# Start-up constants of the cross-attention phase and the Pool engine's wait for them

A Trainium2 kernel in raw Bass, reviewed for correctness before it was run.

## The reference

~~~python
import numpy as np
import jax
import jax.numpy as jnp
def _softmax(x, axis=-1):
    return jax.nn.softmax(x, axis=axis)
def _gelu(x):
    return jax.nn.gelu(x, approximate=True)
def _silu(x):
    return jax.nn.silu(x)
def _sigmoid(x):
    return jax.nn.sigmoid(x)
def _layernorm(x, axis=-1, eps=1e-05):
    m = jnp.mean(x, axis=axis, keepdims=True)
    v = jnp.var(x, axis=axis, keepdims=True)
    return (x - m) / jnp.sqrt(v + eps)
def _scatter_add(tgt, idx, src, axis=0):
    return tgt.at[idx].add(src)
def _segment_sum(src, seg, n):
    return jax.ops.segment_sum(src, seg, n)
kernel_name = 'mk_decoder_postln_d1_seqx_r2_d645f7'
def setup_inputs(seed: int=0):
    np.random.seed(seed)
    _w = jnp.asarray
    def _rec_inputs():
        import jax
        import jax.numpy as jnp
        _rk = jax.random.key(seed)
        x = -0.003407 + 1.001 * jax.random.normal(jax.random.fold_in(_rk, 1), (32, 100, 512), jnp.float32)
        _lenS = 100 - jax.random.randint(jax.random.fold_in(_rk, 7), (32,), 0, max(1, 100 // 4) + 1, jnp.int32)
        _lenS2 = 722 - jax.random.randint(jax.random.fold_in(_rk, 8), (32,), 0, max(1, 722 // 4) + 1, jnp.int32)
        _ctx_1024P = jax.random.normal(jax.random.fold_in(_rk, 11), (32, 16, 512), jnp.float32)
        _ctx_1024c = jax.random.dirichlet(jax.random.fold_in(_rk, 511), 0.3 * jnp.ones((16,), jnp.float32), (32, 722))
        _ctx_1024t = jnp.einsum('bsk,bkd->bsd', _ctx_1024c, _ctx_1024P)
        _ctx_1024t = _ctx_1024t * jax.lax.rsqrt(jnp.mean(jnp.square(_ctx_1024t)) + 1e-12) * 0.953939
        ctx_1024 = -5.72187e-05 + 0.999849 * (_ctx_1024t + 0.3 * jax.random.normal(jax.random.fold_in(_rk, 611), (32, 722, 512), jnp.float32))
        return (x, ctx_1024)
    x, ctx_1024 = _rec_inputs()
    def _L0_attn_setup():
        import jax, jax.numpy as jnp
        import numpy as np
        B, N, D_IN, D_OUT, H = (2, 1024, 512, 512, 16)
        HEAD_DIM = D_OUT // H
        key = jax.random.key(seed)
        ks = jax.random.split(key, 8)
        s = 0.02
        return {'x': jax.random.normal(ks[0], (B, N, D_IN), dtype=jnp.float32), 'Wq': jax.random.normal(ks[1], (D_IN, D_OUT), dtype=jnp.float32) * s, 'Wk': jax.random.normal(ks[2], (D_IN, D_OUT), dtype=jnp.float32) * s, 'Wv': jax.random.normal(ks[3], (D_IN, D_OUT), dtype=jnp.float32) * s, 'Wo': jax.random.normal(ks[4], (D_OUT, D_OUT), dtype=jnp.float32) * s, 'bo': jnp.zeros((D_OUT,), dtype=jnp.float32), 'w': jax.random.uniform(ks[5], (H,), dtype=jnp.float32), 'v': jax.random.uniform(ks[6], (H,), dtype=jnp.float32)}
    _L0_attn_all = _L0_attn_setup()
    _L0_attn_in = {k: v for k, v in _L0_attn_all.items() if k in ('Wq', 'Wk', 'Wv', 'Wo', 'bo', 'w', 'v')}
    del _L0_attn_all
    def _L0_xattn_setup():
        import jax, jax.numpy as jnp
        import numpy as np
        import math
        HIDDEN = 512
        HEADS = 16
        HEAD_DIM = HIDDEN // HEADS
        B, LQ, LK = (8, 16, 4096)
        key = jax.random.key(seed)
        ks = jax.random.split(key, 8)
        s = 1.0 / math.sqrt(HIDDEN)
        return {'query': jax.random.normal(ks[0], (B, LQ, HIDDEN), jnp.float32), 'key': jax.random.normal(ks[1], (B, LK, HIDDEN), jnp.float32), 'value': jax.random.normal(ks[2], (B, LK, HIDDEN), jnp.float32), 'Wq': jax.random.normal(ks[3], (HIDDEN, HIDDEN), jnp.float32) * s, 'bq': jnp.zeros((HIDDEN,), jnp.float32), 'Wk': jax.random.normal(ks[4], (HIDDEN, HIDDEN), jnp.float32) * s, 'bk': jnp.zeros((HIDDEN,), jnp.float32), 'Wv': jax.random.normal(ks[5], (HIDDEN, HIDDEN), jnp.float32) * s, 'bv': jnp.zeros((HIDDEN,), jnp.float32), 'Wo': jax.random.normal(ks[6], (HIDDEN, HIDDEN), jnp.float32) * s, 'bo': jnp.zeros((HIDDEN,), jnp.float32)}
    _L0_xattn_all = _L0_xattn_setup()
    _L0_xattn_in = {k: v for k, v in _L0_xattn_all.items() if k in ('Wq', 'bq', 'Wk', 'bk', 'Wv', 'bv', 'Wo', 'bo')}
    del _L0_xattn_all
    def _L0_ffn_setup():
        import jax, jax.numpy as jnp
        import numpy as np
        DIM = 512
        HIDDEN = 1536
        SCALE = 1.0 / 127.0
        def _dequant(w_int, dtype):
            return w_int.astype(dtype) * jnp.asarray(SCALE, dtype)
        key = jax.random.key(seed)
        k_x, k_g, k_u, k_d = jax.random.split(key, 4)
        x = jax.random.normal(k_x, (4, 1024, DIM), dtype=jnp.float32)
        w_gate = jax.random.randint(k_g, (HIDDEN, DIM), -127, 128, dtype=jnp.int32)
        w_up = jax.random.randint(k_u, (HIDDEN, DIM), -127, 128, dtype=jnp.int32)
        w_down = jax.random.randint(k_d, (DIM, HIDDEN), -127, 128, dtype=jnp.int32)
        return {'x': x, 'w_gate': w_gate, 'w_up': w_up, 'w_down': w_down}
    _L0_ffn_all = _L0_ffn_setup()
    _L0_ffn_in = {k: v for k, v in _L0_ffn_all.items() if k in ('w_gate', 'w_up', 'w_down')}
    del _L0_ffn_all
    return {'x': x, 'ctx_1024': ctx_1024, 'L0_attn_Wq': _L0_attn_in['Wq'], 'L0_attn_Wk': _L0_attn_in['Wk'], 'L0_attn_Wv': _L0_attn_in['Wv'], 'L0_attn_Wo': _L0_attn_in['Wo'], 'L0_attn_bo': _L0_attn_in['bo'], 'L0_attn_w': _L0_attn_in['w'], 'L0_attn_v': _L0_attn_in['v'], 'L0_xattn_Wq': _L0_xattn_in['Wq'], 'L0_xattn_bq': _L0_xattn_in['bq'], 'L0_xattn_Wk': _L0_xattn_in['Wk'], 'L0_xattn_bk': _L0_xattn_in['bk'], 'L0_xattn_Wv': _L0_xattn_in['Wv'], 'L0_xattn_bv': _L0_xattn_in['bv'], 'L0_xattn_Wo': _L0_xattn_in['Wo'], 'L0_xattn_bo': _L0_xattn_in['bo'], 'L0_ffn_w_gate': _L0_ffn_in['w_gate'], 'L0_ffn_w_up': _L0_ffn_in['w_up'], 'L0_ffn_w_down': _L0_ffn_in['w_down']}
def reference(x, ctx_1024, L0_attn_Wq, L0_attn_Wk, L0_attn_Wv, L0_attn_Wo, L0_attn_bo, L0_attn_w, L0_attn_v, L0_xattn_Wq, L0_xattn_bq, L0_xattn_Wk, L0_xattn_bk, L0_xattn_Wv, L0_xattn_bv, L0_xattn_Wo, L0_xattn_bo, L0_ffn_w_gate, L0_ffn_w_up, L0_ffn_w_down):
    import jax
    import jax.numpy as jnp
    def _L0_attn_ref(x, Wq, Wk, Wv, Wo, bo, w, v):
        import jax, jax.numpy as jnp
        import numpy as np
        B, N, D_IN, D_OUT, H = (2, 1024, 512, 512, 16)
        HEAD_DIM = D_OUT // H
        b, n, _ = x.shape
        h = w.shape[0]
        hd = Wq.shape[1] // h
        def proj(W):
            return (x @ W).reshape(b, n, h, hd).transpose(0, 2, 1, 3)
        q, k, val = (proj(Wq), proj(Wk), proj(Wv))
        pos = jnp.arange(n)
        R = jnp.abs(pos[:, None] - pos[None, :]).astype(x.dtype)
        wv = w[:, None, None]
        vv = v[:, None, None]
        R_hat = (1.0 + jnp.exp(vv)) / (1.0 + jnp.exp(vv - wv * R))
        scores = jax.nn.relu(jnp.einsum('bhqd,bhkd->bhqk', q, k)) * R_hat[None]
        causal = jnp.triu(jnp.ones((n, n), dtype=bool), k=1)
        scores = jnp.where(causal[None, None], -jnp.inf, scores)
        attn = jax.nn.softmax(scores / np.sqrt(hd).astype(x.dtype), axis=-1)
        ctx = jnp.einsum('bhqk,bhkd->bhqd', attn, val)
        ctx = ctx.transpose(0, 2, 1, 3).reshape(b, n, h * hd)
        return ctx @ Wo + bo
    def _L0_xattn_ref(query, key, value, Wq, bq, Wk, bk, Wv, bv, Wo, bo):
        import jax, jax.numpy as jnp
        import numpy as np
        import math
        HIDDEN = 512
        HEADS = 16
        HEAD_DIM = HIDDEN // HEADS
        B, LQ, LK = (8, 16, 4096)
        b, lq, _ = query.shape
        lk = key.shape[1]
        q = (query @ Wq.T + bq).reshape(b, lq, HEADS, HEAD_DIM)
        k = (key @ Wk.T + bk).reshape(b, lk, HEADS, HEAD_DIM)
        v = (value @ Wv.T + bv).reshape(b, lk, HEADS, HEAD_DIM)
        scale = 1.0 / math.sqrt(HEAD_DIM)
        scores = jnp.einsum('bqhd,bkhd->bhqk', q * scale, k)
        probs = jax.nn.softmax(scores, axis=-1)
        attn = jnp.einsum('bhqk,bkhd->bqhd', probs, v).reshape(b, lq, HIDDEN)
        return attn @ Wo.T + bo
    def _L0_ffn_ref(x, w_gate, w_up, w_down):
        import jax, jax.numpy as jnp
        import numpy as np
        DIM = 512
        HIDDEN = 1536
        SCALE = 1.0 / 127.0
        def _dequant(w_int, dtype):
            return w_int.astype(dtype) * jnp.asarray(SCALE, dtype)
        wg = _dequant(w_gate, x.dtype)
        wu = _dequant(w_up, x.dtype)
        wd = _dequant(w_down, x.dtype)
        gate = jnp.einsum('bsd,hd->bsh', x, wg)
        up = jnp.einsum('bsd,hd->bsh', x, wu)
        h = jax.nn.silu(gate) * up
        return jnp.einsum('bsh,dh->bsd', h, wd)
    x = _layernorm(x + _L0_attn_ref(x, L0_attn_Wq, L0_attn_Wk, L0_attn_Wv, L0_attn_Wo, L0_attn_bo, L0_attn_w, L0_attn_v), axis=-1)
    x = _layernorm(x + _L0_xattn_ref(x, ctx_1024, ctx_1024, L0_xattn_Wq, L0_xattn_bq, L0_xattn_Wk, L0_xattn_bk, L0_xattn_Wv, L0_xattn_bv, L0_xattn_Wo, L0_xattn_bo), axis=-1)
    x = _layernorm(x + _L0_ffn_ref(x, L0_ffn_w_gate, L0_ffn_w_up, L0_ffn_w_down), axis=-1)
    return x
_drawn_inputs = setup_inputs
def setup_inputs(seed=0):
    import zlib
    import numpy as np
    out = dict(_drawn_inputs(seed))
    spreads = {'L0_attn_bo': (0.0, 0.1),
     'L0_xattn_bq': (0.0, 0.309),
     'L0_xattn_bk': (0.0, 0.8),
     'L0_xattn_bv': (0.0, 0.1),
     'L0_xattn_bo': (0.0, 0.1)}
    factors = {'L0_attn_Wq': 3.077, 'L0_attn_Wk': 3.061, 'L0_attn_w': 8.0, 'L0_attn_v': 8.0}
    for name, (base, spread) in spreads.items():
        noise = np.random.default_rng([zlib.crc32(name.encode()), seed]).standard_normal(out[name].shape)
        drawn = base * np.exp(spread * noise) if base else spread * noise
        out[name] = jnp.asarray(drawn.astype(out[name].dtype))
    for name, factor in factors.items():
        out[name] = (out[name] * factor).astype(out[name].dtype)
    return out
~~~

## The kernel before

This version failed with a semaphore race:

~~~text
SemaphoreRace: Pool (I-10273) waits for semaphore $183 D_consts >= 5, which can be met by Pool (I-10266) (incremented it to 1), Pool (I-10267) (incremented it to 2), DVE (I-16067) (incremented it to 3), Pool (I-10268) (incremented it to 4), Pool (I-10269) (incremented it to 5) and also by Pool (I-10266) (incremented it to 1), Pool (I-10267) (incremented it to 2), Pool (I-10268) (incremented it to 4), Pool (I-10269) (incremented it to 5), Pool (I-10270) (incremented it to 6): on hardware the wait may pass after either.
~~~

Parts that the change does not touch are left out, as marked.

~~~python
from contextlib import ExitStack
import concourse.bass as bass
from concourse import mybir
B, T, S, D, H = 32, 100, 722, 512, 16
HD = D // H
F = 1536
P = 128
KD = D // P
KF = F // P
N = B * T
GT = 640
NG = N // GT
TT = GT // P
HALF = GT // 2
HALF_P = P // 2
QUADS = H // 4
QT = 4 * T
EPS = 1e-5
FSCALE = 1.0 / 127.0
ISQ = float(HD) ** -0.5
EXACT = 4096.0
MASK = 2.0 ** 100
FLOOR = 2.0 ** -90
FAR = -3.0e38
# ... lines 25 to 27 left out
ALU = mybir.AluOpType
ACT = mybir.ActivationFunctionType
AX = mybir.AxisListType
# ... lines 31 to 48 left out
SPLIT = ((0, 0), (0, 1), (1, 0))
# ... lines 50 to 76 left out
def phase_self_attention(nc, sem, passed, xT, wq, wk, wv, w, v, q_d, k_d, v_d, o_d, x, bo, bq, x1_d, cq_d, raws, cross_w,
                         w_gate, w_up, w_down, biggest):
    next_w = raws[0:2]
    HALVES = 2 * KD
    UNITS = 2 * HALVES + TT
    TOTAL = NG * UNITS
    BEFORE = 11
    V_RING = 3
    V_UNIT = (8, 9, 18, 19, 20)
    HH = H // 2
    QU = KD * 2
    TURN_AFTER = {0: 0, 2: 1, 3: 2, 5: 3, 6: 4}
    LAST_UNITS = 28
    with ExitStack() as ctx, ExitStack() as of_attention, ExitStack() as of_units, ExitStack() as of_outputs:
        def sb(name, shape, dt=F32):
            return of_attention.enter_context(nc.sbuf_tensor("A_" + name, shape, dt))
        def right(held, name, shape, dt=F32):
            return held.enter_context(nc.sbuf_tensor(name, shape, dt, side="right"))
# ... lines 95 to 98 left out
        def psum(name):
            return ctx.enter_context(nc.psum_tensor("A_" + name, [P, 512], F32))
# ... lines 101 to 103 left out
        W = [Split(unit_sb, n, [P, KD, D]) for n in ("wq", "wk", "wv")]
# ... lines 105 to 122 left out
        ps_s = ctx.enter_context(nc.psum_tensor("A_ps_s", [P, 4, 512], F32))
# ... lines 124 to 130 left out
        w_high, w_low, rows_loaded = sem("A_w_high"), sem("A_w_low"), sem("A_rows_loaded")
        next_loaded, consts = sem("A_next_loaded"), sem("A_consts")
        arg_done, arg_exp, rhat_step, rhat_done = (sem("A_" + n) for n in ("arg_done", "arg_exp", "rhat_step", "rhat_done"))
        unit_done, unit_out = sem("A_unit_done"), sem("A_unit_out")
# ... lines 135 to 143 left out
        ARGS = 2 + H
# ... lines 145 to 191 left out
        with nc.Block() as block:
# ... lines 193 to 325 left out
            def _(pool):
                pool.iota(dist_i[:, :], [[-1, T]], base=0, channel_multiplier=1).then_inc(consts, 1)
                pool.memset(ident[:, :], 0.0).then_inc(consts, 1)
                pool.wait_ge(consts, 2)
                pool.affine_select(out=ident[:, :], in_=ident[:, :], compare_op=ALU.not_equal, fill=1.0,
                                   base=0, pattern=[[-1, P]], channel_multiplier=1).then_inc(consts, 1)
                def split_x(g, k):
                    if k == 0:
# ... lines 334 to 349 left out
                def add_bias(g, i):
                    if i == 0:
                        pool.wait_ge(xb_loaded, 16 * g + 16)
                    pool.tensor_tensor(xb[:, i, :], xb[:, i, :], bo_b[:, :], ALU.add).then_inc(xb_done, 1)
                pool.memset(minus_half[:, :], -0.5).then_inc(consts, 1)
                second = slice(HALF, GT)
                pool.wait_ge(first_loaded[1], 16)
# ... lines 357 to 492 left out
            def _(dve):
# ... lines 494 to 506 left out
                def table_arguments(m):
                    if m == 0:
                        dve.wait_ge(rows_loaded, 32)
                        dve.wait_ge(consts, 1)
                        dve.tensor_scalar(neg_w[:, :], wb[:, :], -1.0, None, ALU.mult).then_inc(arg_done, 1)
                        dve.tensor_scalar(dist[:, :], dist_i[:, :], 0.0, None, ALU.max).then_inc(arg_done, 1)
# ... lines 513 to 645 left out
            def _(pe):
# ... lines 647 to 725 left out
                for u in range(units_before(0)):
                    unit(u)
                pe.wait_ge(consts, 3)
                for s in range(B + 2):
                    b = s - 2
                    for i in range(4):
                        for u in slot(s, i):
                            unit(u)
                        if s > LAST_UNITS:
                            between(s, i)
                        if b >= 0 and i < 3:
                            transposes(b, i)
                        if b >= 0 and i > 0:
                            weighted_sum(b, i - 1)
                        if i == 2:
                            if s < B:
                                scores(s)
                            if b >= 0:
                                transposes(b, 3)
                    if b >= 0:
                        weighted_sum(b, 3)
                for i in range(2, TT):
                    project_o(0, i)
                pe.wait_ge(rel_done, B)
                pe.wait_ge(pT_done, QUADS * B)
                pe.wait_ge(o_done, B)
                for g in range(NG):
                    for i in range(TT):
                        transpose_x1(g, i)
                        if g + 1 < NG:
                            project_o(g + 1, i)
                    if g == 0:
                        pe.wait_ge(w_low_c, 2 * KD)
                    project_q(g)
    return cross
def phase_cross_attention(nc, sem, passed, ctxT, cq_d, W, bk, bv, o_d):
    ST = -(-S // P)
    LAST = S - (ST - 1) * P
    PARTS = 3
    PART = -(-S // PARTS)
    BANK_HALF = 256
    HALVES = ((0, 362), (362, S))
    PAIRS = H // 2
    KU = 2 * QUADS
    BLOCKS = P // 32
    QB = T // BLOCKS
    RUN = ST * 32
    STEPS = PAIRS * B
    SUM_AFTER = 6
    V_STEP = (5, 6, 7, 9, 10, 11)
    QUERY_STEP = (2, 4, 6, 7)
    PIECE_STEP = (4, 5, 7, 8)
    FIRST = -6
    with ExitStack() as ctx:
        def sb(name, shape, dt=F32):
            return ctx.enter_context(nc.sbuf_tensor("D_" + name, shape, dt))
        def psum(name):
            return ctx.enter_context(nc.psum_tensor("D_" + name, [P, 512], F32))
        craw = [sb(f"craw{i}", [P, S]) for i in range(2)]
        cs = [Split(sb, f"ctx{i}", [P, KD, S]) for i in range(2)]
        ks = sb("keys", [P, QUADS, S])
        vs = [sb(f"values{i}", [P, ST, D]) for i in range(2)]
        qraw = sb("qraw", [P, QUADS, T])
        qs = sb("queries", [P, QUADS, BLOCKS, 32])
        e = [sb(f"e{i}", [P, 2, ST * P]) for i in range(2)]
        turned = [sb(f"turned{i}", [P, BLOCKS, 4, RUN]) for i in range(2)]
        pT = [sb(f"pT{i}", [P, BLOCKS, 4, RUN]) for i in range(2)]
        oo = [sb(f"o{i}", [P, QUADS, T]) for i in range(2)]
        bk_c, bv_c = sb("bk_c", [P, KD]), sb("bv_c", [P, KD])
        neg_max, rowsum, inv = (sb(n, [P, 4]) for n in ("neg_max", "rowsum", "inv"))
        ps_s = ctx.enter_context(nc.psum_tensor("D_ps_s", [P, 4 * PARTS * BANK_HALF], F32))
        of_head = ps_s[:, :].rearrange("p (h a c) -> p h a c", h=4, a=PARTS)
        ps_p = [psum(f"ps_p{i}") for i in range(2)]
        b_loaded, consts = sem("D_b_loaded"), sem("D_consts")
        c_loaded = [sem("D_c_loaded0"), sem("D_c_loaded1")]
        first_loaded = [sem(f"D_first_loaded{k}") for k in range(KD)]
        c_high, c_low = sem("D_c_high"), sem("D_c_low")
        q_loaded, q_done = sem("D_q_loaded"), sem("D_q_done")
        u_done, k_done, v_done = sem("D_u_done"), sem("D_k_done"), sem("D_v_done")
        s_done, max_done, exp_done = sem("D_s_done"), sem("D_max_done"), sem("D_exp_done")
        inv_done, turn_done = sem("D_inv_done"), sem("D_turn_done")
        norm_done = [sem("D_norm_done0"), sem("D_norm_done1")]
        moved = [sem(f"D_moved{m}") for m in range(QUADS)]
        pv_done, o_done = sem("D_pv_done"), sem("D_o_done")
        stored = [sem("D_stored0"), sem("D_stored1")]
        def parts_of(n):
            return of_head[:, n % 4, :, 0:PART]
        def moved_count(quad):
            return 16 * BLOCKS * BLOCKS * (quad // QUADS + 1)
        def moved_sem(quad):
            return moved[quad % QUADS]
        unit_at, sum_at, piece_at, queries_at = {}, {}, {}, {}
        for b in range(B):
            for u in range(KU):
                unit_at.setdefault(PAIRS * (b - 1) + u + 2, []).append(("k", b, u))
            for i in range(ST):
                unit_at.setdefault(PAIRS * (b - 1) + V_STEP[i], []).append(("v", b, i))
            for m in range(QUADS):
                sum_at[PAIRS * b + 2 * m + SUM_AFTER] = QUADS * b + m
                queries_at[PAIRS * (b - 1) + QUERY_STEP[m]] = (b, m)
            for k in range(KD):
                if b > 0:
                    piece_at.setdefault(PAIRS * (b - 2) + PIECE_STEP[k], []).append((b, k))
        for s in unit_at:
            unit_at[s].sort()
        every_step = range(FIRST, STEPS + SUM_AFTER)
        turn, unit_count, before = {}, {}, []
        for s in every_step:
            for item in ([("o", sum_at[s], 0)] if s in sum_at else []) + unit_at.get(s, []):
                turn[item] = len(before)
                before.append(item)
                if item[0] != "o":
                    unit_count[item] = len(unit_count) + 1
        def bank(*item):
            return ps_p[turn[item] % 2]
        def wait_bank(pe, *item):
            if turn[item] < 2:
                return
            kind, b, n = before[turn[item] - 2]
            if kind == "k":
                pe.wait_ge(k_done, KU * b + n + 1)
            elif kind == "v":
                pe.wait_ge(v_done, ST * b + n + 1)
            else:
                pe.wait_ge(o_done, b + 1)
        with nc.Block() as block:
            spare = vs[1][:, :, :].rearrange("p a n -> p (a n)")
            first_raw = [craw[0][:, :], craw[1][:, :], spare[:, 0:S], spare[:, S:2 * S]]
            assert 2 * S <= (ST - 1) * D
            @block.sync
            def _(sp):
                c_rows = ctxT.rearrange("b (k p) t -> b p k t", p=P)
                o_rows = o_d.rearrange("(m p) t -> p m t", p=P)
                q_rows = cq_d.rearrange("(m p) t -> p m t", p=P)
                def load_ctx(b, k):
                    wait(sp, c_low, KD * b + k - 1)
                    sp.dma_start(craw[k % 2][:, :], c_rows[b, :, k, :]).then_inc(c_loaded[k % 2], 16)
                def load_q(b):
                    wait(sp, q_done, QUADS * b)
                    sp.dma_start(qraw[:, :, :], q_rows[:, :, col(b * T, T)]).then_inc(q_loaded, 16)
                def store(b):
                    sp.wait_ge(o_done, QUADS * (b + 1))
                    sp.dma_start(o_rows[:, :, col(b * T, T)], oo[b % 2][:, :, :]).then_inc(stored[b % 2], 16)
                def move(quad):
                    sp.wait_ge(turn_done, 4 * quad + 4)
                    wait(sp, pv_done, quad - 1)
                    for d in range(1, BLOCKS):
                        for a in (0, 2, 1, 3):
                            j = (a + d) % BLOCKS
                            sp.dma_start(pT[quad % 2][32 * j:32 * (j + 1), a, :, :],
                                         turned[quad % 2][32 * a:32 * (a + 1), j, :, :]).then_inc(moved_sem(quad), 16)
                for k in range(KD):
                    sp.dma_start(first_raw[k], c_rows[0, :, k, :]).then_inc(first_loaded[k], 16)
                sp.dma_start(bk_c[:, :], bk).then_inc(b_loaded, 16)
                sp.dma_start(bv_c[:, :], bv).then_inc(b_loaded, 16)
                load_q(0)
                for k in range(KD):
                    load_ctx(1, k)
                for b in range(B):
                    if b + 1 < B:
                        load_q(b + 1)
                    if b > 0:
                        move(QUADS * b - 1)
                    if b + 2 < B:
                        load_ctx(b + 2, 0)
                        load_ctx(b + 2, 1)
                    move(QUADS * b)
                    if b > 0:
                        store(b - 1)
                    move(QUADS * b + 1)
                    if b + 2 < B:
                        load_ctx(b + 2, 2)
                        load_ctx(b + 2, 3)
                    move(QUADS * b + 2)
                move(QUADS * B - 1)
                store(B - 1)
                for par in range(2):
                    sp.wait_ge(stored[par], 16 * (B // 2))
            @block.gpsimd
            def _(pool):
                def normalise_first(s):
                    pool.wait_ge(inv_done, 2 * s + 1)
                    head = e[s % 2][:, 0, 0:S]
                    pool.tensor_scalar(head, head, inv[:, 2 * (s % 2):2 * (s % 2) + 1], None, ALU.mult)\
                        .then_inc(norm_done[0], 1)
                def block_queries(b, m):
                    pool.wait_ge(q_loaded, 16 * (b + 1))
                    wait(pool, s_done, QUADS * (b - 1) + m + 1)
                    pool.tensor_copy(qs[:, m, :, 0:QB], qraw[:, m, :].rearrange("p (a q) -> p a q", a=BLOCKS))\
                        .then_inc(q_done, 1)
                def split_piece(b, k):
                    if k == 0:
                        wait(pool, u_done, max((unit_count[i] for i in unit_count if i[1] == b - 2), default=0))
                    wait_apart(pool, c_loaded[k % 2], 32 * (b - 1) + 16 * (k // 2) + 16, passed)
                    pool.tensor_copy(cs[b % 2][0][:, k, :], craw[k % 2][:, :]).then_inc(c_high, 1)
                    pool.wait_ge(c_high, KD * b + k + 1)
                    pool.tensor_tensor(cs[b % 2][1][:, k, :], craw[k % 2][:, :],
                                       cs[b % 2][0][:, k, :].bitcast(F32), ALU.subtract).then_inc(c_low, 1)
                for i in range(2):
                    pool.memset(e[i][:, :, S:ST * P], 0.0).then_inc(consts, 1)
                    pool.memset(vs[i][:, ST - 1, :], 0.0).then_inc(consts, 1)
                pool.memset(qs[:, :, :, :], 0.0).then_inc(consts, 1)
                pool.wait_ge(consts, 5)
                pool.wait_ge(c_low, KD)
                for s in range(-PAIRS, STEPS):
                    if s >= 0:
                        normalise_first(s)
                    if s in queries_at:
                        block_queries(*queries_at[s])
                    for b, k in piece_at.get(s, []):
                        split_piece(b, k)
            @block.scalar
            def _(act):
                def take_keys(b, u):
                    m, (first, end) = u // 2, HALVES[u % 2]
                    act.wait_ge(u_done, unit_count["k", b, u])
                    wait(act, s_done, QUADS * (b - 1) + m + 1)
                    act.activation(ks[:, m, first:end], bank("k", b, u)[:, 0:end - first], ACT.Identity,
                                   bias=bk_c[:, m:m + 1]).then_inc(k_done, 1)
                def take_values(b, i):
                    rows = P if i < ST - 1 else LAST
                    act.wait_ge(u_done, unit_count["v", b, i])
                    if i == 0:
                        wait(act, pv_done, QUADS * (b - 1))
                    act.activation(vs[b % 2][0:rows, i, :], bank("v", b, i)[0:rows, 0:D], ACT.Copy).then_inc(v_done, 1)
                def exps(n):
                    act.wait_ge(max_done, 2 * (n // 2) + 2)
                    wait(act, turn_done, 2 * (n // 2) - 2)
                    act.activation(e[n // 2 % 2][:, n % 2, 0:PARTS * PART].rearrange("p (a c) -> p a c", a=PARTS),
                                   parts_of(n), ACT.Exp, bias=neg_max[:, n % 4:n % 4 + 1],
                                   accum_out=rowsum[:, n % 4:n % 4 + 1]).then_inc(exp_done, 1)
                def normalise_second(s):
                    act.wait_ge(inv_done, 2 * s + 2)
                    head = e[s % 2][:, 1, 0:S]
                    act.activation(head, head, ACT.Copy, scale=inv[:, 2 * (s % 2) + 1:2 * (s % 2) + 2])\
                       .then_inc(norm_done[1], 1)
                def move_diagonal(s):
                    quad = s // 2 - 1
                    act.wait_ge(turn_done, 4 * quad + 4)
                    wait(act, pv_done, quad - 1)
                    for a in ((0, 2), (1, 3))[s % 2]:
                        rows = slice(32 * a, 32 * (a + 1))
                        act.dma_start(pT[quad % 2][rows, a, :, :], turned[quad % 2][rows, a, :, :])\
                           .then_inc(moved_sem(quad), 16)
                for k in range(KD):
                    act.wait_ge(first_loaded[k], 16)
                    act.activation(cs[0][0][:, k, :], first_raw[k], ACT.Copy).then_inc(c_high, 1)
                act.wait_ge(consts, 6)
                act.wait_ge(b_loaded, 32)
                for s in range(FIRST, STEPS + 2):
                    if s >= STEPS:
                        move_diagonal(s)
                        continue
                    if s >= 0:
                        exps(2 * s)
                        exps(2 * s + 1)
                    for kind, b, n in unit_at.get(s, []):
                        if kind == "k":
                            take_keys(b, n)
                    if s >= 0:
                        normalise_second(s)
                    for kind, b, n in unit_at.get(s, []):
                        if kind == "v":
                            take_values(b, n)
                    if s > 1:
                        move_diagonal(s)
            @block.vector
            def _(dve):
                def maximum(n):
                    dve.wait_ge(s_done, n // 4 + 1)
                    wait(dve, exp_done, n - 3)
                    dve.tensor_reduce(neg_max[:, n % 4:n % 4 + 1], parts_of(n), AX.XY, ALU.max, negate=True)\
                       .then_inc(max_done, 1)
                def inverse(n):
                    dve.wait_ge(exp_done, n + 1)
                    wait(dve, norm_done[n % 2], n // 2 - 1)
                    dve.reciprocal(inv[:, n % 4:n % 4 + 1], rowsum[:, n % 4:n % 4 + 1]).then_inc(inv_done, 1)
                def turn_blocks(s, h):
                    quad = s // 2
                    dve.wait_ge(norm_done[h], s + 1)
                    if quad > 1:
                        dve.wait_ge(moved_sem(quad - 2), moved_count(quad - 2))
                    dve.transpose(turned[quad % 2][:, :, 2 * (s % 2) + h, :].rearrange("p j (t r) -> p t j r", r=32),
                                  e[s % 2][:, h, :].rearrange("p (t j r) -> p t j r", j=BLOCKS, r=32))\
                       .then_inc(turn_done, 1)
                def take_result(quad):
                    b, m = quad // QUADS, quad % QUADS
                    dve.wait_ge(pv_done, quad + 1)
                    if m == 0:
                        wait(dve, stored[b % 2], 16 * (b // 2))
                    dve.tensor_scalar(oo[b % 2][:, m, :], bank("o", quad, 0)[:, 0:T], bv_c[:, m:m + 1], None, ALU.add)\
                       .then_inc(o_done, 1)
                dve.memset(of_head[:, :, PARTS - 1, PART - 1:PART], FAR).then_inc(consts, 1)
                for k in range(KD):
                    dve.wait_ge(c_high, k + 1)
                    dve.wait_ge(first_loaded[k], 16)
                    dve.tensor_tensor(cs[0][1][:, k, :], first_raw[k], cs[0][0][:, k, :].bitcast(F32),
                                      ALU.subtract).then_inc(c_low, 1)
                dve.wait_ge(b_loaded, 32)
                dve.wait_ge(consts, 6)
                for s in range(STEPS + SUM_AFTER):
                    if s < STEPS:
                        maximum(2 * s)
                        maximum(2 * s + 1)
                    if s in sum_at:
                        take_result(sum_at[s])
                    for h in range(2):
                        if 0 < s <= STEPS:
                            turn_blocks(s - 1, h)
                        if s < STEPS:
                            inverse(2 * s + h)
            @block.tensor
            def _(pe):
                def keys_unit(b, u):
                    m, (first, end) = u // 2, HALVES[u % 2]
                    if u == 0:
                        pe.wait_ge(c_low, KD * (b + 1))
                    wait_bank(pe, "k", b, u)
                    products(pe, bank("k", b, u)[:, 0:end - first], SPLIT, KD,
                             lambda a, k: W[0][a][:, k, m * P:(m + 1) * P],
                             lambda a, k: cs[b % 2][a][:, k, first:end]).then_inc(u_done, 1)
                def values_unit(b, i):
                    rows = P if i < ST - 1 else LAST
                    wait_bank(pe, "v", b, i)
                    products(pe, bank("v", b, i)[0:rows, 0:D], SPLIT, KD,
                             lambda a, k: cs[b % 2][a][:, k, i * P:i * P + rows],
                             lambda a, k: W[1][a][:, k, :]).then_inc(u_done, 1)
                def scores(quad):
                    b, m = quad // QUADS, quad % QUADS
                    pe.wait_ge(q_done, quad + 1)
                    pe.wait_ge(k_done, KU * b + 2 * m + 2)
                    wait(pe, exp_done, 4 * quad)
                    for a in range(PARTS):
                        first, end = a * PART, min(a * PART + PART, S)
                        for j in range(4):
                            rows = slice(HD * j, HD * (j + 1))
                            last = pe.matmul(of_head[:, j, a, 0:end - first],
                                             qs[rows, m, :, :].rearrange("p a q -> p (a q)"), ks[rows, m, first:end],
                                             start=True, stop=True, tile_position=(HD * j, 0))
                    last.then_inc(s_done, 1)
                def weighted_sum(quad):
                    b, m = quad // QUADS, quad % QUADS
                    pe.wait_ge(moved_sem(quad), moved_count(quad))
                    if m == 0:
                        pe.wait_ge(v_done, ST * (b + 1))
                    wait_bank(pe, "o", quad, 0)
                    out = bank("o", quad, 0)
                    for i in range(ST):
                        for j in range(4):
                            c = m * P + j * HD
                            last = pe.matmul(out[HD * j:HD * (j + 1), 0:T], vs[b % 2][:, i, c:c + HD],
                                             pT[quad % 2][:, :, j, 32 * i:32 * i + QB],
                                             start=(i == 0), stop=(i == ST - 1), tile_position=(0, HD * j))
                    last.then_inc(pv_done, 1)
                pe.wait_ge(consts, 6)
                for s in every_step:
                    if 0 <= s < STEPS and s % 2 == 0:
                        scores(s // 2)
                    if s in sum_at:
                        weighted_sum(sum_at[s])
                    for kind, b, n in unit_at.get(s, []):
                        if kind == "k":
                            keys_unit(b, n)
                        else:
                            values_unit(b, n)
def phase_feed_forward(nc, sem, passed, o_d, x1_d, wo, bo, w_gate, w_up, w_down, biggest, out):
    PIECES = 3 * KD
    SLOTS = 4
    with ExitStack() as ctx:
        def sb(name, shape, dt=F32):
            return ctx.enter_context(nc.sbuf_tensor("E_" + name, shape, dt))
        def psum(name):
            return ctx.enter_context(nc.psum_tensor("E_" + name, [P, 512], F32))
        with nc.sbuf_tensor("E_w_f32", [P, PIECES, F], F32) as w_f32:
            pass
        w_f32r = sb("w_f32r", [P, PIECES, F], F32R)
        with nc.sbuf_tensor("E_below", [P, 2 * KF * GT - SLOTS * F], F32):
            with nc.sbuf_tensor("E_w_int", [P, SLOTS, F], I32) as w_int:
                pass
        hs = Split(sb, "hidden", [P, KF, GT])
        wos = Split(sb, "wo", [P, KD, D])
        acts = Split(sb, "acts", [P, KD, GT])
        oraw = sb("oraw", [P, KD, GT])
        x2 = sb("x2", [P, TT, D])
        x1b = [sb(f"x1b{i}", [P, D]) for i in range(2)]
        bo_b = sb("bo_b", [P, D])
        gated = [sb(f"gated{i}", [P, HALF]) for i in range(2)]
        r = {n: sb("r_" + n, [P, D]) for n in "ab"}
        stats = {n: sb("stats_" + n, [P, 6]) for n in "ab"}
        mv = {n: sb("mv_" + n, [P, 2]) for n in "ab"}
        var_eps = {n: sb("var_eps_" + n, [P, 1]) for n in "ab"}
        rstd = {n: sb("rstd_" + n, [P, 1]) for n in "ab"}
        y = [sb(f"y{i}", [P, D]) for i in range(2)]
        minus_half, ident = sb("minus_half", [P, 1]), sb("ident", [P, P])
        biggest1, biggest_all = sb("biggest1", [P, 1]), sb("biggest_all", [P, 1])
        inexact = sb("inexact", [P, 1], I32)
        ps_g, ps_u = [psum(f"ps_g{i}") for i in range(2)], [psum(f"ps_u{i}") for i in range(2)]
        ps_t = [psum(f"ps_t{i}") for i in range(2)]
        ps_y, ps_d = psum("ps_y"), psum("ps_d")
        wo_loaded, wo_high, wo_low = sem("E_wo_loaded"), sem("E_wo_high"), sem("E_wo_low")
        int_loaded = [sem(f"E_int_loaded{i}") for i in range(SLOTS)]
        int_done = sem("E_int_done")
        all_max, flagged = sem("E_all_max"), sem("E_flagged")
        b_loaded, consts = sem("E_b_loaded"), sem("E_consts")
        o_loaded = sem("E_o_loaded")
        o_high, o_low = sem("E_o_high"), sem("E_o_low")
# ... lines 1132 to 1143 left out
        HU = 2 * KF
# ... lines 1145 to 1159 left out
        with nc.Block() as block:
# ... lines 1161 to 1209 left out
            def _(pool):
                pool.memset(minus_half[:, :], -0.5).then_inc(consts, 1)
                pool.memset(ident[:, :], 0.0).then_inc(consts, 1)
                pool.wait_ge(consts, 2)
                pool.affine_select(out=ident[:, :], in_=ident[:, :], compare_op=ALU.not_equal, fill=1.0,
                                   base=0, pattern=[[-1, P]], channel_multiplier=1).then_inc(consts, 1)
                pool.wait_ge(b_loaded, 16)
                def add_bias(g, i):
# ... lines 1218 to 1387 left out
            def _(pe):
# ... lines 1389 to 1443 left out
                pe.wait_ge(wo_low, 1)
                pe.wait_ge(consts, 3)
                for i in range(TT):
                    project_o(0, i)
# ... lines 1448 to 1455 left out
def build_decoder(nc, x, xT, ctxT, a_wq, a_wk, a_wv, a_wo, a_bo, a_w, a_v,
                  x_wq, x_bq, x_wk, x_bk, x_wv, x_bv, x_wo, x_bo, w_gate, w_up, w_down, out):
    with ExitStack() as ctx:
        def sem(name):
            return ctx.enter_context(nc.semaphore(name))
        def dram(name, shape):
            return nc.dram_tensor(name, shape, F32, kind="Internal").ap()
# ... lines 1463 to 1466 left out
        biggest = ctx.enter_context(nc.sbuf_tensor("biggest", [P, 3], F32))
        with ExitStack() as outer:
            def cross_w(name, shape, dt):
                return outer.enter_context(nc.sbuf_tensor(name, shape, dt))
# ... lines 1471 to 1474 left out
def kernel(x, ctx_1024, L0_attn_Wq, L0_attn_Wk, L0_attn_Wv, L0_attn_Wo, L0_attn_bo, L0_attn_w, L0_attn_v,
# ... lines 1476 to 1496 left out
    for name, a in given.items():
        arrays["in_" + name] = np.ascontiguousarray(a)
        args[name] = nc.dram_tensor("in_" + name, arrays["in_" + name].shape,
                                    mybir.dt.from_np(arrays["in_" + name].dtype), kind="ExternalInput").ap()
    args["out"] = nc.dram_tensor("out_0", [N, D], F32, kind="ExternalOutput").ap()
# ... lines 1502 to 1505 left out
~~~

## The change

The cross-attention phase prepares its constants in parallel: Pool clears the padding of the probability, value and query tiles, while DVE writes a large negative number into the one unused score column of each head in PSUM. All of these writes count on the semaphore `D_consts`. The change makes Pool wait for the full set of six, as the other engines already do, so that the wait has only one meaning.

~~~diff
--- before.py
+++ after.py
@@ -924,9 +924,9 @@
                 for i in range(2):
                     pool.memset(e[i][:, :, S:ST * P], 0.0).then_inc(consts, 1)
                     pool.memset(vs[i][:, ST - 1, :], 0.0).then_inc(consts, 1)
                 pool.memset(qs[:, :, :, :], 0.0).then_inc(consts, 1)
-                pool.wait_ge(consts, 5)
+                pool.wait_ge(consts, 6)
                 pool.wait_ge(c_low, KD)
                 for s in range(-PAIRS, STEPS):
                     if s >= 0:
                         normalise_first(s)
~~~

## The check

The check is the build for the chip, then a run in the instruction-level simulator with its race detector on. The run must end, and the outputs must be finite and agree with the reference within bounds. The ways it can end:

A. it passes
B. a data race: two accesses to the same memory (SBUF, PSUM or DRAM) that nothing orders, a PSUM bank conflict among them
C. a semaphore race: a wait that different increments can meet, or an increment or clear that is not ordered with a wait and can change what the wait sees
D. deadlock or hang: instructions wait on each other for ever, whether the build finds the cycle, the simulator stops, or the run times out
E. NaN or inf turns up in an output or on the way
F. wrong values: finite, but they differ from the reference by more than the check allows
G. a read of memory that was never written or still holds another tile's data, or an access out of bounds
H. the build refuses the kernel: no space, an operand or instruction that the hardware rules do not allow, or a check of the builder such as low-precision accumulation
I. the chip stops the program with an error

## The review, before the run

**`consts` in the cross-attention phase.** Pool increments it twice in each of two trips (`e[i]`, `vs[i]`) and once for `qs`, which makes 5. DVE adds one with `dve.memset(of_head[:, :, PARTS - 1, PART - 1:PART], FAR)`, for a total of 6. The old Pool wait for 5 could be met with or without the DVE increment. All four waits (Pool, ACT, DVE, PE) now ask for 6, so only the complete set satisfies them. The DVE memset is DVE's first instruction and waits for nothing, so the larger count cannot deadlock.

**Other semaphores with two incrementing engines.**
- `c_high`: ACT gives 1 to 4. Pool adds only after `pool.wait_ge(c_low, KD)`, and DVE's fourth `c_low` follows `c_high >= 4`. Ordered.
- `c_low`: DVE gives 1 to 4, and the same Pool wait separates Pool's increments. Ordered.
- `moved[m]`: 12 SP and 4 ACT transfers give 256 per quad, and every wait asks for the whole multiple. Transfers of quad q+4 need `pv_done >= q+3` and `turn_done >= 4(q+4)+4`. Both come after the PE and DVE waits for quad q.

**DMA semaphores.** `c_loaded[k % 2]` has one load in flight. The next load needs `c_low >= KD*b + k - 1`, which is the count after the piece that used that `craw` buffer. `q_loaded` and `stored[b % 2]` are spaced the same way by `q_done` and `o_done`. `b_loaded` is awaited only at 32.

**Score PSUM.** Head h, part a sits at column (3h+a)·256. Heads 0 and 1 share bank 1, and heads 2 and 3 share bank 4. Collisions are the main hazard here, since the PSUM page of the Trainium skill counts two engines reading one bank and quadrant together as an error.
- `exps` waits for `max_done >= 2*(n // 2) + 2`, so both maxima of its pair are finished. DVE may then move to the other pair, whose banks (0–2 against 3–5) are disjoint.
- PE writes the next quad only after `exp_done >= 4*quad`.
- Four consecutive row-tiled matmuls always hit four different banks.

**The FAR column.** 3·241 = 723, and the last part's matmul writes 240 columns, so column 240 keeps -3e38. `start=True` clears written-bits and not data, as the same skill page says. The exponential gives 0 there, and `e` columns 723–767 stay zero from the memset.

**Projection banks.** `before` lists items in the order PE issues them, and `wait_bank` waits for the consumer two turns back. Each bank has one reader at a time.

**Buffers used again.**
- `e[s % 2]`: `turn_done >= 2s-2` covers step s-2.
- `inv`: `norm_done` covers it. `neg_max`: `exp_done >= n-3` covers it.
- `rowsum`: inverse, then normalise, then turn, then `exps` of step s+2.
- `turned`: `moved_count(quad - 2)`. `pT`: `pv_done >= quad-1`.
- `vs`: `pv_done >= 4(b-1)`. `ks` and `qs`: `s_done`.
- `cs[b % 2]`: the largest unit count of batch b-2.
- `spare` in `vs[1]` ends at 1444, below the memset at 2560. It is overwritten only after `c_low >= 8`.

**Deadlock.** SP is the tightest chain.
- `load_ctx(b+2, 1)` needs Pool step 8b, and the `move(4b)` behind it is needed at PE step 8b+6.
- `store(b-1)` needs DVE step 8b+4, and the `move(4b+1)` behind it is needed at PE step 8b+8.
- `load_ctx(b+2, 3)` needs Pool step 8b+5. The `move(4b+2)` behind it is needed by DVE at step 8b+9.
- ACT's `move_diagonal(s)` needs PE's sum of step s, which PE issues before that step's units.

No cycle appears.

**Layout.** `turned[32a+r, j, h, 32t+q]` moves to `pT[32j+r, a, h, 32t+q]`. This matches `vs` rows and 4·25 = 100 queries. The last value tile has 82 live rows and zeros below them.

**Least trust.** The old run was reported at the opening of this phase, so its steady loop and the feed-forward phase behind it have no evidence from that report. In the visible feed-forward code only Pool increments `E_consts`, up to 3, and PE waits for 3. In self-attention the visible increments of `A_consts` also come from Pool alone.

Chances: A 0.83, B 0.04, C 0.05, D 0.02, E 0.01, F 0.03, G 0.01, H 0.005, I 0.005.

Forecast: A.

## The result

The version failed with a data race.

~~~text
PsumBankConflict: PSUM bank conflict (core 0): PE WRITE(D_ps_s) and the earlier PE WRITE(D_ps_s) both use PSUM bank 1, partitions 0-31, and nothing orders them: the earlier instruction is PE instruction #3800 and engine PE is only synchronized with PE instructions through #3774. PSUM collision: two Tensor Engine matmuls from different row tiles (stationary operands at SBUF partitions 32 and 0, tiling mode 32x128) write the same PSUM bank quadrant (partitions 0-127 and 0-127) without ordering. The PE array runs different row tiles of one tiling mode concurrently; on trn2 this is NRT error 1004 (PSUM_COLLISION) at 4 or more fp32 columns per matmul and silently wrong sums at 1-2 columns. Order the two with a semaphore wait, or put them on different banks. (neuron-cc's scheduler fences such pairs, in a pass concourse does not run; Tile serializes the accesses to each PSUM bank.)
Prior Instruction I-21082 :  PE Matmult out=[dt.float32@D_ps_s_set+768:[[3072, 128], [1, 241]]] in=[dt.float32@D_keys_set+92416:[[2888, 32], [1, 241]], dt.float32@D_queries_set+16384:[[512, 32], [1, 128]]] start_tensor_calc=True stop_tensor_calc=True tile_size=(32, 128) tile_position=(32, 0) 
Current Instruction I-21089 :  PE Matmult out=[dt.float32@D_ps_s_set+512:[[3072, 128], [1, 240]]] in=[dt.float32@D_keys_set+482:[[2888, 32], [1, 240]], dt.float32@D_queries_set:[[512, 32], [1, 128]]] start_tensor_calc=True stop_tensor_calc=True tile_size=(32, 128) tile_position=(0, 0) 
~~~

## The repair

A later version passed the same check. Against the failing version:

~~~diff
--- before.py
+++ after.py
@@ -797,18 +797,19 @@
         of_head = ps_s[:, :].rearrange("p (h a c) -> p h a c", h=4, a=PARTS)
         ps_p = [psum(f"ps_p{i}") for i in range(2)]
         b_loaded, consts = sem("D_b_loaded"), sem("D_consts")
         c_loaded = [sem("D_c_loaded0"), sem("D_c_loaded1")]
         first_loaded = [sem(f"D_first_loaded{k}") for k in range(KD)]
         c_high, c_low = sem("D_c_high"), sem("D_c_low")
         q_loaded, q_done = sem("D_q_loaded"), sem("D_q_done")
         u_done, k_done, v_done = sem("D_u_done"), sem("D_k_done"), sem("D_v_done")
         s_done, max_done, exp_done = sem("D_s_done"), sem("D_max_done"), sem("D_exp_done")
+        left_bank = sem("D_left_bank")
         inv_done, turn_done = sem("D_inv_done"), sem("D_turn_done")
         norm_done = [sem("D_norm_done0"), sem("D_norm_done1")]
         moved = [sem(f"D_moved{m}") for m in range(QUADS)]
         pv_done, o_done = sem("D_pv_done"), sem("D_o_done")
         stored = [sem("D_stored0"), sem("D_stored1")]
         def parts_of(n):
             return of_head[:, n % 4, :, 0:PART]
         def moved_count(quad):
             return 16 * BLOCKS * BLOCKS * (quad // QUADS + 1)
@@ -1049,26 +1050,34 @@
                     wait_bank(pe, "v", b, i)
                     products(pe, bank("v", b, i)[0:rows, 0:D], SPLIT, KD,
                              lambda a, k: cs[b % 2][a][:, k, i * P:i * P + rows],
                              lambda a, k: W[1][a][:, k, :]).then_inc(u_done, 1)
                 def scores(quad):
                     b, m = quad // QUADS, quad % QUADS
                     pe.wait_ge(q_done, quad + 1)
                     pe.wait_ge(k_done, KU * b + 2 * m + 2)
                     wait(pe, exp_done, 4 * quad)
-                    for a in range(PARTS):
+                    def part(j, a):
                         first, end = a * PART, min(a * PART + PART, S)
-                        for j in range(4):
-                            rows = slice(HD * j, HD * (j + 1))
-                            last = pe.matmul(of_head[:, j, a, 0:end - first],
-                                             qs[rows, m, :, :].rearrange("p a q -> p (a q)"), ks[rows, m, first:end],
-                                             start=True, stop=True, tile_position=(HD * j, 0))
-                    last.then_inc(s_done, 1)
+                        rows = slice(HD * j, HD * (j + 1))
+                        return pe.matmul(of_head[:, j, a, 0:end - first],
+                                         qs[rows, m, :, :].rearrange("p a q -> p (a q)"), ks[rows, m, first:end],
+                                         start=True, stop=True, tile_position=(HD * j, 0))
+                    part(0, 0)
+                    part(1, 0).then_inc(left_bank, 1)
+                    part(2, 0)
+                    part(3, 0).then_inc(left_bank, 1)
+                    for j in range(4):
+                        part(j, 1)
+                    pe.wait_ge(left_bank, 2 * (quad + 1))
+                    for j in range(3):
+                        part(j, 2)
+                    part(3, 2).then_inc(s_done, 1)
                 def weighted_sum(quad):
                     b, m = quad // QUADS, quad % QUADS
                     pe.wait_ge(moved_sem(quad), moved_count(quad))
                     if m == 0:
                         pe.wait_ge(v_done, ST * (b + 1))
                     wait_bank(pe, "o", quad, 0)
                     out = bank("o", quad, 0)
                     for i in range(ST):
                         for j in range(4):
~~~

## Which parts matter

Each of these was run through the same check:

- only the part of the repair at lines 806 to 806 (from `inv_done, turn_done = sem("D_inv_done"), sem("D_turn_done")`) of the failing version: failed with a data race, as before

## Why

**The fault.** It is the loop nest in `scores`, which the change did not touch: `for a in range(PARTS):` outside `for j in range(4):`. Each matmul writes `of_head[:, j, a, 0:end - first]` with `tile_position=(HD * j, 0)`.

Head j, part a starts at column (3j + a)·256, and a PSUM bank holds 512 fp32 columns. The banks are therefore:

| head | a=0 | a=1 | a=2 |
|---|---|---|---|
| 0 | 0 | 0 | 1 |
| 1 | 1 | 2 | 2 |
| 2 | 3 | 3 | 4 |
| 3 | 4 | 5 | 5 |

Bank 1 holds (0, 2) and (1, 0), which come from the row tiles at partitions 0 and 32. Bank 4 holds (2, 2) and (3, 0), from row tiles 64 and 96. In the other banks both parts belong to one head and so to one row tile.

The columns are disjoint, but each output spans all 128 partitions because `qs` supplies 4·32 = 128 output rows. The two writes therefore share a bank in every quadrant.

**How the message arises.** The earlier instruction writes at offset 768 = 3·256, 241 columns, tile (32, 0). That is j=1, a=0, the second of the twelve matmuls. The current one writes at offset 512 = 2·256, 240 columns, tile (0, 0), with keys from 482 = 2·241. That is j=0, a=2, the ninth. The instruction numbers I-21082 and I-21089 are seven apart, which agrees.

All the waits in `scores` stand before the first of the twelve matmuls, and the only increment, `last.then_inc(s_done, 1)`, is on the twelfth. Nothing between the second and the ninth tells PE that the second has finished. The checker does not accept issue order between writes from different row tiles of one tiling mode to one bank and quadrant as ordering.

**The change.** `pool.wait_ge(consts, 6)` removed the ambiguous wait. The run then went past the point where the earlier version had stopped and met this older fault.

**The repair.** The matmuls keep their order and their banks. `part(1, 0)` and `part(3, 0)` now increment `left_bank`, the second users' partners in banks 1 and 4. `pe.wait_ge(left_bank, 2 * (quad + 1))` stands before every a=2 matmul. Two increments per call make the wait need both, so PE has seen (1, 0) and (3, 0) complete before it issues (0, 2) and (2, 2). This is real ordering, so it cures the fault and does not merely silence the check.

The line `left_bank = sem("D_left_bank")` is needed to name the semaphore. Alone it orders nothing, and its run failed with a data race as before. The `part` helper and the unrolled calls only make room for the increments and the wait.

**Not settled.** The message covers the bank 1 pair only; the bank 4 pair follows from the same arithmetic. No run shows whether one increment on `part(3, 0)` would be enough, or whether another layout with whole banks per head would pass.

## On a chip

It may do harm on a chip: the PSUM page of the Trainium skill records that two TensorE writes from different row tiles of one tiling mode into one bank and quadrant raise error 1004 at four or more fp32 columns, and these write 241 and 240. Nothing shown settles whether matmuls seven places apart would actually overlap in time: row tile 0 first has two other matmuls to stream, and the same page says that matmuls start and complete in program order. The code contains no wait that rules the overlap out.

## The review in hindsight

The review computed the right map: "Heads 0 and 1 share bank 1, and heads 2 and 3 share bank 4." It then tested that sharing against DVE and ACT. For PE against itself it offered one sentence: "Four consecutive row-tiled matmuls always hit four different banks."

That sentence is true, but relying on it assumes that matmuls four or more places apart are ordered. No line of `scores` was quoted for that, and none exists. Listing all twelve matmuls with bank and row tile would have shown bank 1 written second by tile 32 and ninth by tile 0. It would also have shown bank 4 written fourth by tile 96 and eleventh by tile 64, with no wait between.

The check of `consts` was right. The "Least trust" paragraph pointed to the steady loop and the later phase as a whole, although it did observe that the earlier report said nothing about them. B received only 0.04, while the review itself named collisions as the main hazard.

## What to carry to other kernels

When matmuls use different row tiles, list every write with its bank, quadrants and row tile over the whole group. Any two writes from different row tiles of one tiling mode to one bank and quadrant need a wait or an explicit drain between them that shows the completion of the earlier one, however far apart they are issued and even if their columns are disjoint. Look hardest where a per-head region is not a whole number of banks, because neighbouring heads can then share one. A fix for the first reported fault says nothing of code that the failed run had not reached.
